# A change to a kernel

A Trainium2 kernel in Tile for eight cores. Each change is traced through the code before it is run; then its result is given, and at the end why.

## The inputs

From the reference program:

~~~python
kernel_name = 'mk_adaln_d1_jaxref_r8_377d10'
_drawn_inputs = setup_float32
def setup_float32(seed: int=0):
    np.random.seed(seed)
    _w = jnp.asarray
    def _L0_attn_setup():
        import jax, jax.numpy as jnp
        import numpy as np
        B, T, C = (4, 512, 128)
        key = jax.random.key(0)
        x = jax.random.normal(key, (B, T, C), dtype=jnp.float32)
        return {'x': x}
    _L0_attn_in = _L0_attn_setup()
    def _L0_ffn_setup():
        import jax, jax.numpy as jnp
        import numpy as np
        B, SEQ, D, E, F = (4, 128, 128, 8, 512)
        CAPACITY = 2
        key = jax.random.key(0)
        ks = jax.random.split(key, 8)
        x = jax.random.normal(ks[0], (B, SEQ, D), jnp.float32)
        gate_weight = jax.random.normal(ks[1], (E, D), jnp.float32) * 0.006
        W1 = jax.random.normal(ks[2], (E, D, F), jnp.float32) * (1.0 / np.sqrt(D))
        b1 = jnp.zeros((E, F), jnp.float32)
        W2 = jax.random.normal(ks[3], (E, F, D), jnp.float32) * (1.0 / np.sqrt(F))
        b2 = jnp.zeros((E, D), jnp.float32)
        Ws1 = jax.random.normal(ks[4], (D, F), jnp.float32) * (1.0 / np.sqrt(D))
        bs1 = jnp.zeros((F,), jnp.float32)
        Ws2 = jax.random.normal(ks[5], (F, D), jnp.float32) * (1.0 / np.sqrt(F))
        bs2 = jnp.zeros((D,), jnp.float32)
        return {'x': x, 'gate_weight': gate_weight, 'W1': W1, 'b1': b1, 'W2': W2, 'b2': b2, 'Ws1': Ws1, 'bs1': bs1, 'Ws2': Ws2, 'bs2': bs2}
    _L0_ffn_in = _L0_ffn_setup()
    _L0_c = _w((lambda *s: np.random.randn(*s).astype(np.float32) * 0.05)(2, 128))
    _L0_wmod = _w((lambda *s: np.random.randn(*s).astype(np.float32) * 0.05)(128, 6 * 128) * 128 ** (-0.5))
    _d = {'L0_attn_x': _L0_attn_in['x'], 'L0_ffn_gate_weight': _L0_ffn_in['gate_weight'], 'L0_ffn_W1': _L0_ffn_in['W1'], 'L0_ffn_b1': _L0_ffn_in['b1'], 'L0_ffn_W2': _L0_ffn_in['W2'], 'L0_ffn_b2': _L0_ffn_in['b2'], 'L0_ffn_Ws1': _L0_ffn_in['Ws1'], 'L0_ffn_bs1': _L0_ffn_in['bs1'], 'L0_ffn_Ws2': _L0_ffn_in['Ws2'], 'L0_ffn_bs2': _L0_ffn_in['bs2'], 'L0_c': _L0_c, 'L0_wmod': _L0_wmod}
    _x0 = _d['L0_attn_x']
    _d['L0_attn_x'] = jax.random.normal(jax.random.fold_in(jax.random.key(0), 1), (2, 2048, 128), dtype=_x0.dtype)
    del _x0
    return _d
def setup_float32(seed=0):
    import zlib
    import numpy as np
    out = dict(_drawn_inputs(seed))
    spreads = {'L0_ffn_b1': (0.0, 2.0),
     'L0_ffn_b2': (0.0, 0.8),
     'L0_ffn_bs1': (0.0, 0.515),
     'L0_ffn_bs2': (0.0, 0.34)}
    factors = {}
    for name, (base, spread) in spreads.items():
        noise = np.random.default_rng([zlib.crc32(name.encode()), seed]).standard_normal(out[name].shape)
        drawn = base * np.exp(spread * noise) if base else spread * noise
        out[name] = jnp.asarray(drawn.astype(out[name].dtype))
    for name, factor in factors.items():
        out[name] = (out[name] * factor).astype(out[name].dtype)
    return out
def setup_inputs():
    return {k: jnp.asarray(v).astype(jnp.bfloat16) for k, v in setup_float32(0).items()}
~~~

## The kernel

This version passes the check below.

~~~python
import numpy as np
import ml_dtypes
from concourse import mybir
import concourse.bass as bass
AF = mybir.ActivationFunctionType
ALU = mybir.AluOpType
AX = mybir.AxisListType
F32 = mybir.dt.float32
BF = mybir.dt.bfloat16
I16 = mybir.dt.int16
T = 512
KTOP = 8192.0
D = 128
E = 8
ALPHA = 0.25
RG = [list(range(8))]
def input_shard_spec():
    return {
        "L0_attn_x": ("core_a", ("core_b", "hbm"), None),
        "L0_c": ("core_a", None),
    }
def _tables():
    bf = ml_dtypes.bfloat16
    p = np.arange(128)
    caus = np.zeros((8, 128, 8, 128), np.float32)
    pref = np.zeros((8, 33, 4, 128), np.float32)
    pref[:, 32] = 1.0
    for r in range(8):
        for j in range(4):
            inv = 1.0 / (512 * (r % 4) + 4 * p + j + 1.0)
            caus[r, :, j, :] = (p[:, None] <= p[None, :]) * inv[None, :]
            caus[r, :, 4 + j, :] = (p[:, None] < p[None, :]) * inv[None, :]
            for s in range(8):
                if s // 4 == r // 4 and s < r:
                    pref[r, s, j, :] = inv
    f32c = np.zeros((128, 196), np.float32)
    f32c[:, :128] = np.eye(128) - 1.0 / 128
    f32c[:, 128:160] = np.repeat(np.eye(32), 4, axis=0)
    f32c[:, 160:192] = np.repeat(np.arange(32)[:, None] > np.arange(32)[None, :], 4, axis=0)
    f32c[:, 192:196] = np.arange(128)[:, None] % 4 == np.arange(4)[None, :]
    cst = np.zeros((128, 520), np.uint16)
    cst[:, :392] = f32c.view(np.uint16)
    cst[:, 392:] = np.eye(128).astype(bf).view(np.uint16)
    return (caus.reshape(8, 128, 1024).astype(bf), pref.reshape(8, 33, 512).astype(bf), cst.view(bf))
def kernel(tc, ins, outs):
    nc = tc.nc
    ET = mybir.EngineType
    caus_np, pref_np, cst_np = _tables()
    caus_d = nc.inline_tensor(caus_np, "tab_caus")
    pref_d = nc.inline_tensor(pref_np, "tab_pref")
    cst_d = nc.inline_tensor(cst_np, "tab_cst")
    with tc.sbuf_pool(name="sb", bufs=1) as sb, tc.sbuf_pool(name="wk", bufs=4) as wk, \
            tc.psum_pool(name="psb", bufs=2) as psb, tc.psum_pool(name="psy", bufs=2) as psy, \
            tc.psum_pool(name="psa", bufs=1) as psa, tc.psum_pool(name="psm", bufs=1) as psm:
        slots = sb.tile([8, 128], BF, name="slots")
        hall = [sb.tile([128, 8, 32], F32, name=f"hall{k}") for k in range(2)]
        every = [sb.tile([128, 8, n * D], BF, name=f"every{k}") for k, n in enumerate((2, 2))]
        with tc.collective(replica_groups=RG, shared_outs=[t[:] for t in (slots, *hall, *every)], sems=6) as cc:
            with tc.manual_schedule(engines={ET.PE, ET.DVE, ET.Activation, ET.SP, ET.Pool}):
                _body(tc, cc, ins, outs, (caus_d, pref_d, cst_d), sb, wk, psb, psy, psa, psm, slots, hall, every)
class _Plan:
    LAT = {"PE": 0.2, "ACT": 0.15, "DVE": 0.13, "Pool": 0.15, "SP": 0.1}
    AHEAD = {"PE": 0.2, "ACT": 0.1, "DVE": 0.3, "Pool": 1.2, "SP": 0.0}
    def __init__(self):
        self.ops = {}
    def add(self, name, eng, dur, prio, fn, deps=(), t0=0.0, tail=0.0):
        assert name not in self.ops
        self.ops[name] = dict(eng=eng, dur=dur, prio=prio, fn=fn, deps=list(deps), t0=t0, tail=tail)
    def run(self):
        left, end, free, order = dict(self.ops), {}, {e: 0.0 for e in self.LAT}, []
        while left:
            best = None
            for eng in self.LAT:
                cand = []
                for n, o in left.items():
                    if o["eng"] == eng and all(d in end for d in o["deps"]):
                        r = o["t0"]
                        for d in o["deps"]:
                            p = self.ops[d]
                            same = p["eng"] == eng and eng in ("PE", "ACT", "Pool") and not p["tail"]
                            r = max(r, end[d] + p["tail"] + (0.0 if same else self.LAT[p["eng"]]))
                        cand.append((max(r, free[eng]), n, o))
                if not cand:
                    continue
                first = min(c[0] for c in cand)
                s, n, o = min((c for c in cand if c[0] <= first + (self.AHEAD[eng] if c[2]["prio"] < 0 else 0.0)),
                              key=lambda c: (c[2]["prio"], c[0]))
                if best is None or s < best[0]:
                    best = (s, n, o)
            s, n, o = best
            end[n] = s + o["dur"]
            free[o["eng"]] = end[n]
            order.append((s, len(order), n))
            del left[n]
        for s, _, n in sorted(order):
            self.ops[n]["fn"]()
        return order
def _after(tc, later, earlier):
    tc.add_manual_dep(later.ins, earlier.ins.name,
                      mybir.DependencyInfo(mybir.DependencyClass.Sync, mybir.DependencyReason.DATA),
                      reason="keep the DMA queues free for the exchange")
def _body(tc, cc, ins, outs, tabs, sb, wk, psb, psy, psa, psm, slots, hall, every):
    nc = tc.nc
    V, S, P, G = nc.vector, nc.scalar, nc.tensor, nc.gpsimd
    x, c, wmod = ins["L0_attn_x"], ins["L0_c"], ins["L0_wmod"]
    caus_d, pref_d, cst_d = tabs
    sem_x, sem_h0, sem_h1, *sem_o = cc.sems
    xt = sb.tile([128, 4, D], BF, name="xt")
    nc.sync.dma_start(out=xt[:], in_=x[0].rearrange("(p j) d -> p j d", j=4))
    cT = sb.tile([128, 1], BF, name="cT")
    nc.scalar.dma_start(out=cT[:], in_=c[:, :].rearrange("o d -> d o"))
    wm = sb.tile([128, 768], BF, name="wm")
    nc.sync.dma_start(out=wm[:], in_=wmod[:, :])
    b1 = sb.tile([128, 4, 512], BF, name="b1")
    G.memset(b1[:].rearrange("p e f -> p (e f)").bitcast(F32), 0.0)
    eps = sb.tile([128, 1], F32, name="eps")
    V.memset(eps[:], 1e-5)
    pre = sb.tile([128, 1], F32, name="pre")
    S.activation(out=pre[:], in_=eps[:], func=AF.Gelu_apprx_tanh)
    ones = sb.tile([128, 512], BF, name="ones")
    V.memset(ones[:], 1.0)
    tiny = sb.tile([128, 1], F32, name="tiny")
    V.memset(tiny[:], 1e-30)
    sg8 = sb.tile([33, 128], BF, name="sg8")
    V.memset(sg8[:], 0.0)
    gw = sb.tile([8, D], BF, name="gw")
    cst = sb.tile([128, 520], BF, name="cst")
    nc.sync.dma_start(out=cst[:], in_=cst_d[:, :])
    nc.sync.dma_start(out=gw[:], in_=ins["L0_ffn_gate_weight"][:, :])
    f32c = cst[:, 0:392].bitcast(F32)
    ident = cst[:, 392:520]
    w1 = [sb.tile([128, n, 512], BF, name=f"w1_{i}") for i, n in enumerate((1, 4, 2, 2))]
    w2 = [sb.tile([128, n, 4, D], BF, name=f"w2_{i}") for i, n in enumerate((1, 4, 4))]
    w1x = lambda e: w1[0][:, 0] if e == 0 else (w1[1][:, e - 1] if e < 5 else w1[2 + (e - 5) // 2][:, (e - 5) % 2])
    w2x = lambda e: w2[0][:, 0] if e == 0 else w2[1 + (e - 1) // 4][:, (e - 1) % 4]
    nc.sync.dma_start(out=w1[2][:], in_=ins["L0_ffn_W1"][4:6].rearrange("e d f -> d e f"))
    pid = nc.sync.partition_id()
    caus = sb.tile([128, 1024], BF, name="caus")
    nc.sync.dma_start(out=caus[:], in_=caus_d[bass.ds(pid, 1), :, :].rearrange("o p f -> (o p) f"))
    pref = sb.tile([33, 512], BF, name="pref")
    nc.sync.dma_start(out=pref[:], in_=pref_d[bass.ds(pid, 1), :, :].rearrange("o p f -> (o p) f"))
    nc.sync.dma_start(out=w1[3][:], in_=ins["L0_ffn_W1"][6:8].rearrange("e d f -> d e f"))
    G.dma_start(out=b1[0:1], in_=ins["L0_ffn_b1"][4:8, :].unsqueeze(0))
    b1t = sb.tile([128, 5, 4], BF, name="b1t")
    nc.scalar.dma_start(out=b1t[:, 0], in_=ins["L0_ffn_bs1"][:].rearrange("(p c) -> p c", c=4))
    nc.scalar.dma_start(out=b1t[:, 1:5], in_=ins["L0_ffn_b1"][0:4, :].rearrange("e (p c) -> p e c", c=4))
    b1c = sb.tile([128, 5, 4], F32, name="b1c")
    alpha = sb.tile([128, 1], F32, name="alpha")
    G.memset(alpha[:], ALPHA)
    iot = sb.tile([128, 32, 4], I16, name="iot")
    G.iota(iot[:], pattern=[[1, 32], [0, 4]], base=0, channel_multiplier=0)
    b2 = sb.tile([33, D], BF, name="b2")
    G.memset(b2[:], 0.0)
    gT = sb.tile([33, 4, 128], BF, name="gT")
    G.memset(gT[:].rearrange("p j t -> p (j t)").bitcast(F32), 0.0)
    G.memset(gT[32:33], 1.0)
    ones32 = sb.tile([128, 128], BF, name="ones32")
    V.memset(ones32[:], 1.0 / (128 * ALPHA))
    onesf = sb.tile([32, 128], F32, name="onesf")
    V.memset(onesf[:], 1.0)
    acc = psa.tile([128, 4, D], F32, name="acc")
    for _ in range(5):
        P.matmul(acc[:], ones[:, 0:128], ones[:], start=True, stop=True)
    st1 = sb.tile([128, 4, 6], F32, name="st1")
    mv1 = sb.tile([128, 4, 2], F32, name="mv1")
    rs1 = sb.tile([128, 2, 4], F32, name="rs1")
    th = sb.tile([128, 1], F32, name="th")
    hc = sb.tile([128, 1], F32, name="hc")
    sil = sb.tile([128, 1], F32, name="sil")
    parts = sb.tile([128, 3], BF, name="parts")
    S.activation(out=th[:], in_=cT[:], func=AF.Tanh, scale=0.5)
    V.bn_stats(out=st1[:, 0], in_=xt[:, 0])
    V.tensor_scalar(out=hc[:], in0=cT[:], scalar1=0.5, scalar2=None, op0=ALU.mult)
    V.scalar_tensor_tensor(out=sil[:], in0=th[:], scalar=1.0, in1=hc[:], op0=ALU.add, op1=ALU.mult)
    V.bn_stats(out=st1[:, 1], in_=xt[:, 1])
    V.tensor_copy(out=parts[:, 0:1], in_=sil[:])
    V.bn_stats(out=st1[:, 2], in_=xt[:, 2])
    V.tensor_tensor(out=parts[:, 1:2], in0=sil[:], in1=parts[:, 0:1], op=ALU.subtract)
    rem = sb.tile([128, 1], F32, name="rem")
    V.tensor_tensor(out=rem[:], in0=sil[:], in1=parts[:, 0:1], op=ALU.subtract)
    V.bn_stats(out=st1[:, 3], in_=xt[:, 3])
    V.tensor_tensor(out=parts[:, 2:3], in0=rem[:], in1=parts[:, 1:2], op=ALU.subtract)
    for j in range(4):
        V.bn_aggr(out=mv1[:, j], in_=st1[:, j])
    S.activation(out=rs1[:, 0], in_=mv1[:, :, 1], func=AF.Sqrt, bias=eps[:], scale=1.0)
    modp = psy.tile([128, 512], F32, name="modp", tag="y")
    for k in range(2):
        P.matmul(modp[:, 0:384], parts[:, k:k + 1].broadcast_to([128, 128]), wm[:, 0:384], start=k == 0, stop=False,
                 skip_group_check=True)
    P.matmul(modp[:, 256:384], parts[:, 2:3].broadcast_to([128, 128]), wm[:, 256:384], start=False, stop=True,
             skip_group_check=True)
    colp = psm.tile([128, 512], F32, name="colp", tag="m")
    for i, base in enumerate((384, 512)):
        for k in range(3):
            P.matmul(colp[:, i:i + 1], wm[:, base:base + 128], parts[:, k:k + 1], start=k == 0, stop=k == 2)
    for k in range(3):
        P.matmul(colp[:, 256:384], parts[:, k:k + 1].broadcast_to([128, 128]), wm[:, 640:768], start=k == 0, stop=k == 2)
    gtp = psy.tile([128, 8], BF, name="gtp", tag="y")
    P.transpose(gtp[:], gw[:], ident[0:8, 0:8])
    gtc = sb.tile([128, 8], BF, name="gtc")
    S.activation(out=gtc[:], in_=gtp[:], func=AF.Copy)
    P.matmul(acc[:], ident, xt[:], start=True, stop=False, skip_group_check=True)
    def gain(bank, name, dt):
        g2 = bank[:, 256:384]
        ab = sb.tile([128, 128], F32, name=name + "a")
        S.activation(out=ab[:], in_=g2, func=AF.Abs)
        sg = sb.tile([128, 128], F32, name=name + "s")
        S.activation(out=sg[:], in_=g2, func=AF.Sign, bias=tiny[:])
        g = sb.tile([128, 128], dt, name=name)
        return g, lambda: V.scalar_tensor_tensor(out=g[:], in0=ab[:], scalar=0.25, in1=sg[:], op0=ALU.max, op1=ALU.mult)
    gab, fa = gain(modp, "ga", F32)
    cols = sb.tile([128, 3], F32, name="cols")
    V.reciprocal(out=rs1[:, 1], in_=rs1[:, 0])
    xn = sb.tile([128, 4, D], BF, name="xn")
    totp = psy.tile([128, 512], F32, name="totp", tag="y")
    def xrow(j):
        V.tensor_scalar(out=xn[:, j], in0=xt[:, j], scalar1=mv1[:, j, 0:1], scalar2=rs1[:, 1, j:j + 1],
                        op0=ALU.subtract, op1=ALU.mult)
        P.matmul(totp[0:1, 0:128], ones[:, 0:1], xn[:, j], start=j == 0, stop=j == 3)
    xrow(0)
    V.tensor_scalar(out=cols[:, 0:1], in0=colp[:, 0:1], scalar1=1.0 / (128 * ALPHA), scalar2=None, op0=ALU.mult)
    V.tensor_scalar(out=cols[:, 1:2], in0=colp[:, 1:2], scalar1=1.0, scalar2=None, op0=ALU.add)
    A16 = sb.tile([128, 128], BF, name="A16")
    V.tensor_copy(out=cols[:, 2:3], in_=colp[:, 0:1])
    w1t = sb.tile([128, 4, 512], BF, name="w1t")
    wps = [psb.tile([128, 2, 512], F32, name="wp", tag="big") for _ in range(2)]
    def trb(e):
        P.matmul(wps[(e - 5) // 2][:, (e - 5) % 2], ones32[:], b1[:, e - 5], start=True, stop=False)
    def tra(e):
        P.matmul(wps[(e - 5) // 2][:, (e - 5) % 2], A16[:], w1x(e), start=False, stop=True)
    def ev(e):
        S.activation(out=w1t[:, e - 5], in_=wps[(e - 5) // 2][:, (e - 5) % 2], func=AF.Copy)
    S.activation(out=A16[:], in_=f32c[:, 0:128], func=AF.Identity, scale=cols[:, 1:2], bias=cols[:, 0:1])
    gbb, fb = gain(colp, "gb", BF)
    xrow(1)
    trb(5)
    xrow(2)
    tra(5)
    fa()
    xrow(3)
    Gr = sb.tile([128, 128], BF, name="Gr")
    V.scalar_tensor_tensor(out=Gr[:], in0=modp[:, 128:256], scalar=1.0, in1=gab[:], op0=ALU.add, op1=ALU.mult)
    xg = sb.tile([128, 4, D], BF, name="xg")
    spread_g = Gr[:].unsqueeze(1).broadcast_to([128, 2, 128])
    V.tensor_tensor(out=xg[:, 0:2], in0=xn[:, 0:2], in1=spread_g, op=ALU.mult)
    tot = sb.tile([1, 128], BF, name="tot")
    totc = S.activation(out=tot[:], in_=totp[0:1, 0:128], func=AF.Copy)
    cc.remote_dma_broadcast_einops(slots[:], tot[:], remote_sem=sem_x, repeat="R p f -> S (R p) f")
    V.tensor_tensor(out=xg[:, 2:4], in0=xn[:, 2:4], in1=spread_g, op=ALU.mult)
    V.tensor_tensor(out=sg8[32:33], in0=modp[32:33, 0:128], in1=gab[32:33], op=ALU.mult)
    ev(5)
    late = [nc.sync.dma_start(out=w1[0][:, 0], in_=ins["L0_ffn_Ws1"][:, :]),
            nc.sync.dma_start(out=w1[1][:], in_=ins["L0_ffn_W1"][0:4].rearrange("e d f -> d e f")),
            nc.sync.dma_start(out=w2[0][:, 0], in_=ins["L0_ffn_Ws2"][:, :].rearrange("(p c) d -> p c d", c=4)),
            nc.sync.dma_start(out=w2[1][:], in_=ins["L0_ffn_W2"][0:4].rearrange("e (p c) d -> p e c d", c=4)),
            nc.sync.dma_start(out=b2[0:8], in_=ins["L0_ffn_b2"][:, :]),
            nc.sync.dma_start(out=b2[32:33], in_=ins["L0_ffn_bs2"][:].unsqueeze(0)),
            nc.sync.dma_start(out=w2[2][:], in_=ins["L0_ffn_W2"][4:8].rearrange("e (p c) d -> p e c d", c=4))]
    for d in late:
        _after(tc, d, totc)
    for i in range(4):
        for j in range(4):
            m = j if i <= j else 4 + j
            P.matmul(acc[:, j], caus[:, m * 128:(m + 1) * 128], xg[:, i], start=False, stop=False, skip_group_check=True)
    fb()
    V.tensor_copy(out=b1c[:], in_=b1t[:])
    cc.wait_inc(sem_x, 16, acquire=[slots[:]])
    V.tensor_tensor(out=sg8[0:8], in0=slots[:], in1=Gr[0:8], op=ALU.mult)
    for j in range(4):
        P.matmul(acc[:, j], pref[:, j * 128:(j + 1) * 128], sg8[:], start=False, stop=True, skip_group_check=True)
    for e in (6, 7, 8):
        trb(e)
        tra(e)
    st2 = sb.tile([128, 4, 6], F32, name="st2")
    mv2 = sb.tile([128, 4, 2], F32, name="mv2")
    rs2 = sb.tile([128, 2, 4], F32, name="rs2")
    z = sb.tile([128, 4, D], BF, name="z")
    zT = sb.tile([128, 4, 128], BF, name="zT")
    hT = sb.tile([128, 4, 128], BF, name="hT")
    zps = [psy.tile([128, 2, 128], BF, name="zp", tag="y") for _ in range(2)]
    for hf in (0, 2):
        for j in (hf, hf + 1):
            V.bn_stats(out=st2[:, j], in_=acc[:, j])
        for j in (hf, hf + 1):
            V.bn_aggr(out=mv2[:, j], in_=st2[:, j])
        S.activation(out=rs2[:, 0, hf:hf + 2], in_=mv2[:, hf:hf + 2, 1], func=AF.Sqrt, bias=eps[:], scale=1.0)
        if hf == 0:
            ev(6)
    V.reciprocal(out=rs2[:, 1, 0:2], in_=rs2[:, 0, 0:2])
    ev(7)
    nmr = sb.tile([128, 1], F32, name="nmr")
    def zrow(j):
        if j == 2:
            S.activation(out=z[:, j], in_=acc[:, j], func=AF.Identity, scale=rs2[:, 1, j:j + 1], bias=nmr[:])
        else:
            V.tensor_scalar(out=z[:, j], in0=acc[:, j], scalar1=mv2[:, j, 0:1], scalar2=rs2[:, 1, j:j + 1],
                            op0=ALU.subtract, op1=ALU.mult)
        P.transpose(zps[j // 2][:, j % 2], z[:, j], ident)
    def lift(hf):
        V.tensor_scalar(out=hT[:, 2 * hf:2 * hf + 2], in0=zps[hf][:], scalar1=cols[:, 1:2], scalar2=cols[:, 2:3],
                        op0=ALU.mult, op1=ALU.add)
    zrow(0)
    V.reciprocal(out=rs2[:, 1, 2:4], in_=rs2[:, 0, 2:4])
    V.scalar_tensor_tensor(out=nmr[:], in0=mv2[:, 2, 0:1], scalar=-1.0, in1=rs2[:, 1, 2:3], op0=ALU.mult, op1=ALU.mult)
    zrow(1)
    zrow(2)
    zrow(3)
    ev(8)
    S.activation(out=pre[:], in_=eps[:], func=AF.Gelu_apprx_tanh)
    lift(0)
    lift(1)
    for hf in range(2):
        S.activation(out=zT[:, 2 * hf:2 * hf + 2], in_=zps[hf][:], func=AF.Identity, bias=alpha[:], scale=1.0)
    w2g = sb.tile([128, 9, 4, D], BF, name="w2g")
    b2g = sb.tile([33, D], BF, name="b2g")
    plan = _Plan()
    add = plan.add
    zTf = zT[:].rearrange("p j t -> p (j t)")
    hTf = hT[:].rearrange("p j t -> p (j t)")
    w1c = lambda e, ch: (w1x(e) if e < 5 else w1t[:, e - 5]).rearrange("d (p c) -> d c p", c=4)[:, ch]
    hp_, h_, yp_ = {}, {}, {}
    ys = sb.tile([128, 4, 4, D], BF, name="ys")
    accs = [sb.tile([128, D], F32, name=f"accs{j}") for j in range(4)]
    accb = {j: sb.tile([128, D], F32, name=f"accb{j}") for j in (2, 3)}
    o = sb.tile([128, 4, D], BF, name="o")
    gate = sb.tile([128, 4, 8], F32, name="gate")
    gate16 = sb.tile([128, 4, 8], BF, name="gate16")
    units = {10 + n: [(0, 5 + n), (1, 5 + n)] for n in range(4)}
    units.update({14 + n: [(2 + n // 2, 5 + 2 * (n % 2) + i) for i in range(2)] for n in range(4)})
    members = {4: [10, 11], 5: [12, 13], 6: [14, 15], 7: [16], 8: [17]}
    bank = {u: b for b, us in members.items() for u in us}
    KEPT = (0, 1, 2, 3)
    BY_POOL = (0, 1)
    def upr(e, ch):
        if ch % 2 == 0:
            hp_[e, ch // 2] = psb.tile([128, 2, 512], F32, name="hr2", tag="big")
        P.matmul(hp_[e, ch // 2][:, ch % 2], w1c(e, ch), hTf, start=True, stop=True)
    def actr(e, ch):
        if ch == 0:
            h_[-e] = wk.tile([128, 4, 512], BF, name="hr", tag="hr", bufs=3)
        S.activation(out=h_[-e][:, ch], in_=hp_[e, ch // 2][:, ch % 2], func=AF.Gelu_apprx_tanh, bias=b1c[:, e, ch:ch + 1],
                     scale=1.0)
    def downr(e, j):
        if e and j == 0:
            yp_[e - 1] = psy.tile([128, 4, 128], F32, name="yp", tag="y")
        for ch in range(4):
            hid = h_[-e][:, ch, j * 128:j * 128 + 128]
            if e == 0:
                P.matmul(acc[:, j], hid, w2g[:, 0, ch], start=False, stop=True, skip_group_check=True)
            else:
                P.matmul(yp_[e - 1][:, j], hid, w2g[:, e, ch], start=ch == 0, stop=ch == 3)
    def up(u, part):
        if part == 0:
            hp_[u] = psb.tile([128, 2, 4, 128], F32, name="hp2", tag="big")
        (j0, e0), (j1, e1) = units[u]
        if e0 == e1:
            for ch in (2 * part, 2 * part + 1):
                P.matmul(hp_[u][:].rearrange("p a c t -> p (a c t)")[:, ch * 256:ch * 256 + 256], w1c(e0, ch),
                         zTf[:, j0 * 128:j0 * 128 + 256], start=True, stop=True)
        else:
            for ch in range(4):
                P.matmul(hp_[u][:, part, ch], w1c((e0, e1)[part], ch), zT[:, j0], start=True, stop=True)
    def act(u):
        h_[u] = wk.tile([128, 2, 4, 128], BF, name="h", tag="h")
        S.activation(out=h_[u][:], in_=hp_[u][:], func=AF.Gelu_apprx_tanh)
    def hidden(u, i, ch):
        if units[u][0][1] == units[u][1][1]:
            return h_[u][:].rearrange("p a c t -> p (a c t)")[:, ch * 256 + i * 128:ch * 256 + i * 128 + 128]
        return h_[u][:, i, ch]
    def down(u, i):
        j, e = units[u][i]
        b = bank[u]
        if b not in yp_:
            if b < 8:
                yp_[b] = (psm if b == 6 else psy).tile([128, 4, 128], F32, name="yp", tag="m" if b == 6 else "y")
            else:
                yp_[b] = psb.tile([128, 8, 128], F32, name="ypl", tag="big")
        n = members[b].index(u) * 2 + i
        for ch in range(4):
            P.matmul(yp_[b][:, n], hidden(u, i, ch), w2g[:, e, ch], start=ch == 0, stop=ch == 3)
    def gated(dst, j, e, src, first, last):
        if first == "acc":
            V.scalar_tensor_tensor(out=dst, in0=src, scalar=gate[:, j, e - 1:e], in1=acc[:, j], op0=ALU.mult, op1=ALU.add)
        elif first:
            V.tensor_scalar(out=dst, in0=src, scalar1=gate[:, j, e - 1:e], scalar2=None, op0=ALU.mult)
        else:
            V.scalar_tensor_tensor(out=o[:, j] if last else dst, in0=src, scalar=gate[:, j, e - 1:e],
                                   in1=dst, op0=ALU.mult, op1=ALU.add)
    def merge(j):
        V.tensor_tensor(out=o[:, j], in0=accs[j][:], in1=accb[j][:], op=ALU.add)
    def residual(j):
        V.tensor_tensor(out=accs[j][:], in0=accs[j][:], in1=acc[:, j], op=ALU.add)
    def pool_gate(b):
        g = gate[:, :, b:b + 1].broadcast_to([128, 4, 128])
        G.tensor_tensor(out=ys[:, b], in0=ys[:, b], in1=g, op=ALU.mult)
    def pool_add(b):
        P.matmul(acc[:], ident, ys[:, b], start=False, stop=True, skip_group_check=True)
    def keep(b, i):
        V.tensor_copy(out=ys[:, b, 2 * i:2 * i + 2], in_=yp_[b][:, 2 * i:2 * i + 2])
    def fold(e, eng):
        eng.tensor_tensor(out=w2g[:, e], in0=w2x(e), in1=gbb[:].unsqueeze(1).broadcast_to([128, 4, 128]), op=ALU.mult)
    def foldb():
        G.tensor_tensor(out=b2g[:], in0=b2[:], in1=gbb[0:33], op=ALU.mult)
    def share(k):
        j0, n = ((0, 2), (2, 1), (3, 1))[k]
        e = (every[0][:], every[1][:, :, 0:128], every[1][:, :, 128:256])[k]
        cc.remote_dma_broadcast_einops(e, o[:, j0:j0 + n].rearrange("p j d -> p (j d)"), remote_sem=sem_o[k],
                                       repeat="R p f -> S p R f")
    def store(k):
        for i in ((0,), (1, 2))[k]:
            cc.wait_inc(sem_o[i], 16, acquire=[every[k][:]])
        dst = outs[0][:, :, :].flatten_outer_dims().rearrange("(r p j) d -> p r (j d)", r=8, j=4)
        nc.sync.dma_start(out=dst[:, :, k * 256:k * 256 + 256], in_=every[k][:])
    lgp = psm.tile([128, 4, 8], F32, name="lgp", tag="m")
    for j in range(4):
        P.matmul(lgp[:, j], hT[:, j], gtc[:], start=True, stop=True)
    mx = sb.tile([128, 4], F32, name="mx")
    sh = sb.tile([128, 4, 8], F32, name="sh")
    tnh = sb.tile([128, 4, 8], F32, name="tnh")
    den = sb.tile([128, 4, 8], F32, name="den")
    ex = sb.tile([128, 4, 8], F32, name="ex")
    sm = sb.tile([128, 2, 4], F32, name="sm")
    sc = sb.tile([128, 4, 8], F32, name="sc")
    bc = lambda ap: ap.unsqueeze(2).broadcast_to([128, 4, 8])
    spread = lambda a: a[:].rearrange("p (g c) -> p g c", c=4).unsqueeze(2).broadcast_to([128, 8, 32, 4])
    iota4 = iot[:].unsqueeze(1).broadcast_to([128, 8, 32, 4])
    last = [None]
    def chain(name, eng, dur, fn, tail=0.0):
        add(name, eng, dur, -1, fn, [last[0]] if last[0] else [], tail=tail, t0=0.1)
        last[0] = name
    chain("mx", "DVE", 0.1, lambda: V.tensor_reduce(out=mx[:], in_=lgp[:], axis=AX.X, op=ALU.max))
    chain("sh", "DVE", 0.1, lambda: V.tensor_tensor(out=sh[:], in0=lgp[:], in1=bc(mx[:]), op=ALU.subtract))
    chain("tnh", "ACT", 0.12, lambda: S.activation(out=tnh[:], in_=sh[:], func=AF.Tanh, scale=0.5))
    chain("den", "DVE", 0.09, lambda: V.tensor_scalar(out=den[:], in0=tnh[:], scalar1=-1.0, scalar2=1.0, op0=ALU.mult,
                                                      op1=ALU.add))
    chain("rden", "DVE", 0.27, lambda: V.reciprocal(out=den[:], in_=den[:]))
    chain("ex", "DVE", 0.1, lambda: V.scalar_tensor_tensor(out=ex[:], in0=tnh[:], scalar=1.0, in1=den[:], op0=ALU.add,
                                                           op1=ALU.mult))
    chain("sum", "DVE", 0.1, lambda: V.reduce_sum(out=sm[:, 0], in_=ex[:], axis=AX.X))
    chain("rsum", "DVE", 0.1, lambda: V.reciprocal(out=sm[:, 1], in_=sm[:, 0]))
    u64 = sb.tile([128, 4, 8], F32, name="u64")
    uf = u64[:].rearrange("p j e -> p (j e)")
    chain("u64", "DVE", 0.1, lambda: V.scalar_tensor_tensor(out=u64[:], in0=ex[:], scalar=64.0, in1=bc(sm[:, 1]), op0=ALU.mult,
                                                            op1=ALU.mult))
    small = lambda n, dt: sb.tile([128, 32], dt, name=n)
    a0, b0, a1, b1d, a1s = (small(n, I16) for n in ("a0", "b0", "a1", "b1d", "a1s"))
    f0, f1, f2, hi, w_ = (small(n, F32) for n in ("f0", "f1", "f2", "hi", "w_"))
    hot = [sb.tile([128, 8, 32, 4], BF, name=f"hot{k}") for k in range(4)]
    c32 = sb.tile([128, 1], F32, name="c32")
    c1 = sb.tile([128, 1], F32, name="c1")
    thr = sb.tile([128, 1], F32, name="thr")
    off = lambda name, dur, fn, dep: add(name, "DVE", dur, 0.5, fn, dep)
    sts = V.scalar_tensor_tensor
    chain("a0", "DVE", 0.09, lambda: V.tensor_scalar(out=a0[:], in0=uf, scalar1=-0.5, scalar2=31.0, op0=ALU.add, op1=ALU.min))
    chain("f0", "DVE", 0.1, lambda: V.tensor_tensor(out=f0[:], in0=uf, in1=a0[:], op=ALU.subtract))
    chain("hot0", "DVE", 0.6, lambda: V.tensor_tensor(out=hot[0][:], in0=spread(a0), in1=iota4, op=ALU.is_equal))
    chain("b0", "DVE", 0.09, lambda: V.tensor_scalar(out=b0[:], in0=f0[:], scalar1=32.0, scalar2=-0.5, op0=ALU.mult, op1=ALU.add))
    chain("hot1", "DVE", 0.6, lambda: V.tensor_tensor(out=hot[1][:], in0=spread(b0), in1=iota4, op=ALU.is_ge))
    off("f1", 0.1, lambda: sts(out=f1[:], in0=f0[:], scalar=32.0, in1=b0[:], op0=ALU.mult, op1=ALU.subtract), ["hot1"])
    off("hi", 0.1, lambda: sts(out=hi[:], in0=a0[:], scalar=32.0, in1=b0[:], op0=ALU.mult, op1=ALU.add), ["hot1"])
    off("a1", 0.09, lambda: V.tensor_scalar(out=a1[:], in0=f1[:], scalar1=31.0, scalar2=-0.5, op0=ALU.mult, op1=ALU.add), ["f1"])
    off("f2", 0.1, lambda: sts(out=f2[:], in0=f1[:], scalar=31.0, in1=a1[:], op0=ALU.mult, op1=ALU.subtract), ["a1"])
    off("w_", 0.1, lambda: sts(out=w_[:], in0=hi[:], scalar=32.0, in1=a1[:], op0=ALU.mult, op1=ALU.add), ["a1", "hi"])
    off("b1d", 0.09, lambda: V.tensor_scalar(out=b1d[:], in0=f2[:], scalar1=32.0, scalar2=-0.5, op0=ALU.mult, op1=ALU.add),
        ["f2"])
    off("hot3", 0.6, lambda: V.tensor_tensor(out=hot[3][:], in0=spread(b1d), in1=iota4, op=ALU.is_ge), ["b1d"])
    off("sc", 0.09, lambda: V.tensor_scalar(out=sc[:], in0=u64[:], scalar1=1.0 / 64, scalar2=None, op0=ALU.mult), ["hot1"])
    def rank(k, more=()):
        diag = sb.tile([128, 32, 4], F32, name=f"diag{k}")
        hist = sb.tile([128, 32], F32, name=f"hist{k}")
        hs = sb.tile([128, 32], F32, name=f"hs{k}")
        ge = sb.tile([32, 32], F32, name=f"ge{k}")
        na = sb.tile([32, 1], F32, name=f"na{k}")
        ps = {}
        sem = (sem_h0, sem_h1)[k]
        def count():
            ps["h"] = psm.tile([128, 32, 4], F32, name="hp", tag="m")
            for i in range(8):
                P.matmul(ps["h"][:], hot[2 * k][:, i], hot[2 * k + 1][:, i], start=i == 0, stop=i == 7)
        def cumul():
            ps["c"] = psm.tile([32, 32], F32, name="cp", tag="m")
            P.matmul(ps["c"][:], f32c[:, 128:160], hs[:], start=True, stop=False)
            P.matmul(ps["c"][:], f32c[:, 160:192], hs[:, 0:1].broadcast_to([128, 32]), start=False, stop=True)
        def cell():
            ps["n"] = psm.tile([128, 1], F32, name="np_", tag="m")
            P.matmul(ps["n"][:], onesf[:], na[:], start=True, stop=True)
        def send():
            cc.remote_dma_broadcast_einops(hall[k][:], hist[:], remote_sem=sem, repeat="R p f -> S p R f")
            cc.wait_inc(sem, 16, acquire=[hall[k][:]])
        chain(f"count{k}", "PE", 0.53, count)
        plan.ops[f"count{k}"]["deps"] += list(more)
        chain(f"diag{k}", "DVE", 0.2, lambda: V.tensor_tensor(
            out=diag[:], in0=ps["h"][:], in1=f32c[:, 192:196].unsqueeze(1).broadcast_to([128, 32, 4]), op=ALU.mult))
        chain(f"hist{k}", "DVE", 0.2, lambda: V.reduce_sum(out=hist[:], in_=diag[:], axis=AX.X))
        chain(f"send{k}", "Pool", 0.1, send, tail=0.8)
        chain(f"hs{k}", "DVE", 0.34, lambda: V.reduce_sum(out=hs[:], in_=hall[k][:].rearrange("a s b -> a b s"), axis=AX.X))
        chain(f"cumul{k}", "PE", 0.24, cumul)
        chain(f"ge{k}", "DVE", 0.1, lambda: V.tensor_scalar(out=ge[:], in0=ps["c"][:], scalar1=KTOP, scalar2=None,
                                                            op0=ALU.is_ge, op1=ALU.add, accum_out=na[:]))
        chain(f"cell{k}", "PE", 0.24, cell)
        return ps
    ps0 = rank(0)
    chain("c32", "DVE", 0.07, lambda: V.tensor_scalar(out=c32[:], in0=ps0["n"][:], scalar1=-1.0, scalar2=32.0, op0=ALU.add,
                                                      op1=ALU.mult))
    chain("a1s", "DVE", 0.15, lambda: V.tensor_scalar(out=a1s[:], in0=w_[:], scalar1=c32[:], scalar2=31.0, op0=ALU.subtract,
                                                      op1=ALU.min))
    chain("hot2", "DVE", 0.6, lambda: V.tensor_tensor(out=hot[2][:], in0=spread(a1s), in1=iota4, op=ALU.is_equal))
    plan.ops["a1s"]["deps"].append("w_")
    ps1 = rank(1, ["hot3"])
    off("c1", 0.07, lambda: V.tensor_scalar(out=c1[:], in0=c32[:], scalar1=1.0 / 1024, scalar2=-1.0 / (32 * 992), op0=ALU.mult,
                                            op1=ALU.add), ["c32"])
    chain("thr", "DVE", 0.07, lambda: V.tensor_scalar(out=thr[:], in0=ps1["n"][:], scalar1=1.0 / (32 * 992), scalar2=c1[:],
                                                      op0=ALU.mult, op1=ALU.add))
    plan.ops["thr"]["deps"] += ["c1", "sc"]
    chain("gate", "DVE", 0.16, lambda: sts(out=gate[:], in0=u64[:], scalar=thr[:], in1=sc[:], op0=ALU.is_ge, op1=ALU.mult))
    chain("gate16", "DVE", 0.09, lambda: V.tensor_copy(out=gate16[:], in_=gate[:]))
    gTp_ = {}
    def gturn():
        gTp_[0] = psm.tile([8, 4, 128], BF, name="gTp", tag="m")
        for j in range(4):
            P.transpose(gTp_[0][:, j], gate16[:, j], ident)
    def bias_e():
        for j in range(4):
            P.matmul(acc[:, j], gT[:, j], b2g[:], start=False, stop=True, skip_group_check=True)
    chain("gturn", "PE", 0.3, gturn)
    chain("gTc", "DVE", 0.33, lambda: V.tensor_copy(out=gT[0:8], in_=gTp_[0][:]))
    chain("bias_e", "PE", 0.3, bias_e)
    for e in range(9):
        add(f"fold{e}", "Pool", 1.107, e, lambda e=e: fold(e, G))
        if e == 4:
            add("foldb", "Pool", 0.38, 4.5, foldb)
    for e in range(5):
        for ch in range(4):
            n = 2 * e + ch // 2
            dep = [f"actr{(n - 2) // 2}{2 * ((n - 2) % 2) + 1}"] if n >= 2 else []
            add(f"upr{e}{ch}", "PE", 0.262, n, lambda e=e, ch=ch: upr(e, ch), dep + ([f"upr{e}{ch - 1}"] if ch % 2 else []))
            add(f"actr{e}{ch}", "ACT", 0.571, n, lambda e=e, ch=ch: actr(e, ch),
                [f"upr{e}{ch}"] + ([f"downr{e - 3}3"] if e >= 3 and ch == 0 else []))
        for j in range(4):
            dep = [f"actr{e}{ch}" for ch in range(4)] + [f"fold{e}"] + ([f"downr{e}{j - 1}"] if j else [])
            if e >= 3 and j == 0:
                dep += [f"keep{e - 3}0", f"keep{e - 3}1"]
            add(f"downr{e}{j}", "PE", 0.265, 2 * e + 4.5, lambda e=e, j=j: downr(e, j), dep)
    big = ["actr41", "actr43"]
    for u in range(10, 18):
        for part in range(2):
            add(f"up{u}{part}", "PE", 0.262, u, lambda u=u, part=part: up(u, part), [f"up{u}0"] if part else big[-2:-1])
        add(f"act{u}", "ACT", 0.904, u, lambda u=u: act(u), [f"up{u}1"])
        big.append(f"act{u}")
        b = bank[u]
        for i in range(2):
            j, e = units[u][i]
            dep = [f"act{u}", f"fold{e}"] + ([f"down{u}0"] if i else [])
            dep += {4: ["keep20", "keep21"], 5: ["keep30", "keep31"], 6: ["gTc"], 7: ["free4"], 8: ["act16", "up171"]}[b]
            add(f"down{u}{i}", "PE", 0.265, u + 2.5, lambda u=u, i=i: down(u, i), dep)
    left = {j: [] for j in range(4)}
    pooled = []
    for b in KEPT:
        for i in range(2):
            add(f"keep{b}{i}", "DVE", 0.33, 1, lambda b=b, i=i: keep(b, i), [f"downr{b + 1}{2 * i + 1}"])
        if b in BY_POOL:
            add(f"pg{b}", "Pool", 1.0, 20 + b, lambda b=b: pool_gate(b), [f"keep{b}0", f"keep{b}1", "gate"])
            add(f"pa{b}", "PE", 0.27, 7, lambda b=b: pool_add(b), [f"pg{b}"])
            pooled.append(f"pa{b}")
        else:
            for j in range(4):
                left[j].append((b + 1, b, j, [f"keep{b}{j // 2}"]))
    for b, us in members.items():
        for m, u in enumerate(us):
            for i in range(2):
                j, e = units[u][i]
                left[j].append((e, b, 2 * m + i, [f"down{u}1"]))
        add(f"free{b}", "DVE", 0.0, 2 + b, lambda: None, [f"g{j}_{e}" for u in us for j, e in units[u]])
    prev = {}
    for j, row in left.items():
        pb = None
        whole = ["bias_e", f"downr0{j}"] + pooled
        for n, (e, b, pos, dep) in enumerate(row):
            if j < 2 and n == len(row) - 3:
                add(f"res{j}", "DVE", 0.23, 1.8 + b, lambda j=j: residual(j), [prev[j]] + whole)
                prev[j] = f"res{j}"
            side = j >= 2 and e in (4, 6, 8)
            before = pb if side else prev.get(j)
            first = "acc" if side and pb is None else n == 0
            add(f"g{j}_{e}", "DVE", 0.263, 2 + b + (3 if j >= 2 and b in KEPT else 0),
                lambda j=j, e=e, b=b, pos=pos, n=n, k=len(row), side=side, first=first: gated(
                (accb if side else accs)[j][:], j, e, ys[:, b, pos] if b in KEPT else yp_[b][:, pos], first,
                j < 2 and n == k - 1), dep + ([before] if before else ["gate"]) + (whole if first == "acc" else []))
            if side:
                pb = f"g{j}_{e}"
            else:
                prev[j] = f"g{j}_{e}"
        if j >= 2:
            add(f"mrg{j}", "DVE", 0.2, 1.5 + b, lambda j=j: merge(j), [prev[j], pb])
            prev[j] = f"mrg{j}"
    for k, js in enumerate(((0, 1), (2,), (3,))):
        add(f"share{k}", "Pool", 0.1, -1, lambda k=k: share(k), [prev[j] for j in js])
    add("store0", "SP", 0.1, 0, lambda: store(0), ["share0"])
    add("store1", "SP", 0.1, 0, lambda: store(1), ["share1", "share2"])
    plan.run()
~~~

## The check

Each version is built for the chip and then run in the instruction-level simulator with its race detector on. The run must end, and the outputs must be finite and agree with the reference within bounds. A version can fail by a data race, a semaphore race, a deadlock, NaN or inf, wrong values, a read of memory that it has not written, or a refusal by the build. The simulator fills memory that was never written with NaN and refuses most reads of bytes that still belong to an earlier tile. Tile gives a tile its slot at its first write; tiles of one tag take their slots in the order in which the code first writes them, while other ready work may be reordered; a deadlock over slots is found when the kernel is built.

## Change 1, to the kernel above

~~~diff
--- before.py
+++ after.py
@@ -145,8 +145,6 @@
     nc.scalar.dma_start(out=b1t[:, 0], in_=ins["L0_ffn_bs1"][:].rearrange("(p c) -> p c", c=4))
     nc.scalar.dma_start(out=b1t[:, 1:5], in_=ins["L0_ffn_b1"][0:4, :].rearrange("e (p c) -> p e c", c=4))
     b1c = sb.tile([128, 5, 4], F32, name="b1c")
-    alpha = sb.tile([128, 1], F32, name="alpha")
-    G.memset(alpha[:], ALPHA)
     iot = sb.tile([128, 32, 4], I16, name="iot")
     G.iota(iot[:], pattern=[[1, 32], [0, 4]], base=0, channel_multiplier=0)
     b2 = sb.tile([33, D], BF, name="b2")
@@ -199,7 +197,6 @@
     P.transpose(gtp[:], gw[:], ident[0:8, 0:8])
     gtc = sb.tile([128, 8], BF, name="gtc")
     S.activation(out=gtc[:], in_=gtp[:], func=AF.Copy)
-    P.matmul(acc[:], ident, xt[:], start=True, stop=False, skip_group_check=True)
     def gain(bank, name, dt):
         g2 = bank[:, 256:384]
         ab = sb.tile([128, 128], F32, name=name + "a")
@@ -217,11 +214,6 @@
         V.tensor_scalar(out=xn[:, j], in0=xt[:, j], scalar1=mv1[:, j, 0:1], scalar2=rs1[:, 1, j:j + 1],
                         op0=ALU.subtract, op1=ALU.mult)
         P.matmul(totp[0:1, 0:128], ones[:, 0:1], xn[:, j], start=j == 0, stop=j == 3)
-    xrow(0)
-    V.tensor_scalar(out=cols[:, 0:1], in0=colp[:, 0:1], scalar1=1.0 / (128 * ALPHA), scalar2=None, op0=ALU.mult)
-    V.tensor_scalar(out=cols[:, 1:2], in0=colp[:, 1:2], scalar1=1.0, scalar2=None, op0=ALU.add)
-    A16 = sb.tile([128, 128], BF, name="A16")
-    V.tensor_copy(out=cols[:, 2:3], in_=colp[:, 0:1])
     w1t = sb.tile([128, 4, 512], BF, name="w1t")
     wps = [psb.tile([128, 2, 512], F32, name="wp", tag="big") for _ in range(2)]
     def trb(e):
@@ -230,14 +222,21 @@
         P.matmul(wps[(e - 5) // 2][:, (e - 5) % 2], A16[:], w1x(e), start=False, stop=True)
     def ev(e):
         S.activation(out=w1t[:, e - 5], in_=wps[(e - 5) // 2][:, (e - 5) % 2], func=AF.Copy)
+    A16 = sb.tile([128, 128], BF, name="A16")
+    trb(5)
+    xrow(0)
+    trb(6)
+    V.tensor_scalar(out=cols[:, 0:1], in0=colp[:, 0:1], scalar1=1.0 / (128 * ALPHA), scalar2=None, op0=ALU.mult)
+    V.tensor_scalar(out=cols[:, 1:2], in0=colp[:, 1:2], scalar1=1.0, scalar2=None, op0=ALU.add)
+    V.tensor_copy(out=cols[:, 2:3], in_=colp[:, 0:1])
     S.activation(out=A16[:], in_=f32c[:, 0:128], func=AF.Identity, scale=cols[:, 1:2], bias=cols[:, 0:1])
     gbb, fb = gain(colp, "gb", BF)
     xrow(1)
-    trb(5)
+    P.matmul(acc[:], ident, xt[:], start=True, stop=False, skip_group_check=True)
     xrow(2)
-    tra(5)
     fa()
     xrow(3)
+    tra(5)
     Gr = sb.tile([128, 128], BF, name="Gr")
     V.scalar_tensor_tensor(out=Gr[:], in0=modp[:, 128:256], scalar=1.0, in1=gab[:], op0=ALU.add, op1=ALU.mult)
     xg = sb.tile([128, 4, D], BF, name="xg")
@@ -263,12 +262,14 @@
             m = j if i <= j else 4 + j
             P.matmul(acc[:, j], caus[:, m * 128:(m + 1) * 128], xg[:, i], start=False, stop=False, skip_group_check=True)
     fb()
+    tra(6)
+    ev(6)
     V.tensor_copy(out=b1c[:], in_=b1t[:])
     cc.wait_inc(sem_x, 16, acquire=[slots[:]])
     V.tensor_tensor(out=sg8[0:8], in0=slots[:], in1=Gr[0:8], op=ALU.mult)
     for j in range(4):
         P.matmul(acc[:, j], pref[:, j * 128:(j + 1) * 128], sg8[:], start=False, stop=True, skip_group_check=True)
-    for e in (6, 7, 8):
+    for e in (7, 8):
         trb(e)
         tra(e)
     st2 = sb.tile([128, 4, 6], F32, name="st2")
@@ -284,33 +285,24 @@
         for j in (hf, hf + 1):
             V.bn_aggr(out=mv2[:, j], in_=st2[:, j])
         S.activation(out=rs2[:, 0, hf:hf + 2], in_=mv2[:, hf:hf + 2, 1], func=AF.Sqrt, bias=eps[:], scale=1.0)
-        if hf == 0:
-            ev(6)
     V.reciprocal(out=rs2[:, 1, 0:2], in_=rs2[:, 0, 0:2])
     ev(7)
-    nmr = sb.tile([128, 1], F32, name="nmr")
+    ev(8)
+    S.activation(out=pre[:], in_=eps[:], func=AF.Gelu_apprx_tanh)
     def zrow(j):
-        if j == 2:
-            S.activation(out=z[:, j], in_=acc[:, j], func=AF.Identity, scale=rs2[:, 1, j:j + 1], bias=nmr[:])
-        else:
-            V.tensor_scalar(out=z[:, j], in0=acc[:, j], scalar1=mv2[:, j, 0:1], scalar2=rs2[:, 1, j:j + 1],
-                            op0=ALU.subtract, op1=ALU.mult)
+        V.tensor_scalar(out=z[:, j], in0=acc[:, j], scalar1=mv2[:, j, 0:1], scalar2=rs2[:, 1, j:j + 1],
+                        op0=ALU.subtract, op1=ALU.mult)
         P.transpose(zps[j // 2][:, j % 2], z[:, j], ident)
     def lift(hf):
         V.tensor_scalar(out=hT[:, 2 * hf:2 * hf + 2], in0=zps[hf][:], scalar1=cols[:, 1:2], scalar2=cols[:, 2:3],
                         op0=ALU.mult, op1=ALU.add)
     zrow(0)
     V.reciprocal(out=rs2[:, 1, 2:4], in_=rs2[:, 0, 2:4])
-    V.scalar_tensor_tensor(out=nmr[:], in0=mv2[:, 2, 0:1], scalar=-1.0, in1=rs2[:, 1, 2:3], op0=ALU.mult, op1=ALU.mult)
     zrow(1)
     zrow(2)
     zrow(3)
-    ev(8)
-    S.activation(out=pre[:], in_=eps[:], func=AF.Gelu_apprx_tanh)
     lift(0)
     lift(1)
-    for hf in range(2):
-        S.activation(out=zT[:, 2 * hf:2 * hf + 2], in_=zps[hf][:], func=AF.Identity, bias=alpha[:], scale=1.0)
     w2g = sb.tile([128, 9, 4, D], BF, name="w2g")
     b2g = sb.tile([33, D], BF, name="b2g")
     plan = _Plan()
@@ -330,7 +322,7 @@
     members = {4: [10, 11], 5: [12, 13], 6: [14, 15], 7: [16], 8: [17]}
     bank = {u: b for b, us in members.items() for u in us}
     KEPT = (0, 1, 2, 3)
-    BY_POOL = (0, 1)
+    BY_POOL = (0, 1, 2)
     def upr(e, ch):
         if ch % 2 == 0:
             hp_[e, ch // 2] = psb.tile([128, 2, 512], F32, name="hr2", tag="big")
@@ -541,6 +533,10 @@
             if e >= 3 and j == 0:
                 dep += [f"keep{e - 3}0", f"keep{e - 3}1"]
             add(f"downr{e}{j}", "PE", 0.265, 2 * e + 4.5, lambda e=e, j=j: downr(e, j), dep)
+    for hf in range(2):
+        add(f"zt{hf}", "DVE", 0.33, 0.6, lambda hf=hf: V.tensor_scalar(
+            out=zT[:, 2 * hf:2 * hf + 2], in0=zps[hf][:], scalar1=ALPHA, scalar2=None, op0=ALU.add), t0=1.5)
+        plan.ops["downr10"]["deps"].append(f"zt{hf}")
     big = ["actr41", "actr43"]
     for u in range(10, 18):
         for part in range(2):
@@ -581,7 +577,7 @@
                 prev[j] = f"res{j}"
             side = j >= 2 and e in (4, 6, 8)
             before = pb if side else prev.get(j)
-            first = "acc" if side and pb is None else n == 0
+            first = "acc" if side and pb is None else not side and j not in prev
             add(f"g{j}_{e}", "DVE", 0.263, 2 + b + (3 if j >= 2 and b in KEPT else 0),
                 lambda j=j, e=e, b=b, pos=pos, n=n, k=len(row), side=side, first=first: gated(
                 (accb if side else accs)[j][:], j, e, ys[:, b, pos] if b in KEPT else yp_[b][:, pos], first,
~~~

### Trace

1. Hunks in order.
 - `alpha` and its Pool memset go.
 - The `start=True` matmul of `ident` and `xt` into `acc` leaves its early place.
 - `xrow(0)`, the `cols` writes and `A16` move below `trb`/`tra`/`ev`. `trb(5)` now comes first, `trb(6)` follows `xrow(0)`, `acc` restarts after `xrow(1)`, and `tra(5)` follows `xrow(3)` (`wps[0]`, tag `big`).
 - `tra(6)` and `ev(6)` follow the causal matmuls, and the later loop covers 7 and 8.
 - The mid-loop `ev(6)`, `nmr`, the ScalarE `zrow(2)` and the ScalarE writes of `zT` go; `ev(8)` and the Gelu preload move earlier.
 - `BY_POOL` gains 2.
 - `zt0` and `zt1` on DVE write `zT` from `zps` (tag `y`) inside the plan, with an edge into `downr10`.
 - `first` changes for the gated sums.

2. Removed names. Does anything still read `alpha` or `nmr`? `alpha[:]` was read only in the deleted `zT` activation, and `nmr` only in the `j == 2` branch. `ALPHA` is the module constant 0.25 and stays defined. No wait or semaphore leaves with these blocks.

3. Moved `acc` start. The five warm-up matmuls write `acc` with `start=True`. Then comes the identity matmul over all 512 columns, now between `xrow(1)` and `xrow(2)`. The causal matmuls, `start=False`, are issued after `xrow(3)` and after `Gr` exists. No accumulating write falls before the identity start, and `totp` is a tile of another bank. Matmuls keep program order on TensorE, per the Trainium skill's TensorE page. The sum is the same.

4. `wps`. Each tile is [128,2,512] F32, 4 KiB, two banks. e=5 has index (0,0), e=6 (0,1), e=7 (1,0), e=8 (1,1). Both `trb(5)` and `trb(6)` open with `start=True` before either is closed. Does one clear the other's bits? The Trainium skill's PSUM page limits the clear to the 2 KiB bank of the output, and these are two banks. `tra(5)` and `tra(6)`, `start=False`, then add. `ev(5)` reads bank 0 after `tra(5)` and `ev(6)` reads bank 1 after `tra(6)`; Tile orders each pair.

5. Operands of the moved matmuls. `trb(5)` reads `ones32` (DVE memset, earlier) and `b1[:,0]` (Pool memset, then a DMA into partition 0, both earlier). `tra(5)` and `tra(6)` read `w1[2]`, indices 0 and 1, loaded by an early SP DMA that is not in `late`. So PE does not wait there for `totc`, which itself waits for `xrow(3)`: no cycle. `A16` is written by ScalarE from `cols[:,0:2]`, both written just above; `tra(5)` comes later. `A16` and the closures are defined before the calls.

6. `totp` slot. Tag `y` has two slots: `modp`, `gtp`, then `totp`. `gtp`'s last reader is the `gtc` copy, issued before `xrow(0)`. `modp` is read later by `Gr` and `sg8[32:33]`, but `totp` can use the slot of `gtp`, with the order of first writes unchanged. `zps` follow after both are read.

7. ScalarE order. `ev(6)` waits for `tra(6)`, behind the causal matmuls, which need `xg` from DVE. DVE's earlier instructions need only `gab`'s Abs and Sign, already issued. `ev(8)` waits for `tra(8)`, issued before the statistics. The two square roots are issued ahead of `ev(7)`, so nothing DVE needs for `zrow` sits behind them. No circular wait. `zrow(2)` now uses `mv2[:,2,0:1]` and `rs2[:,1,2:3]`; the second reciprocal is issued after `zrow(0)` and before `zrow(2)`.

8. `zt`. Operands: bf16 PSUM in [128,2,128], bf16 SBUF out, one immediate. VectorE may read PSUM at any dtype, and the output is SBUF. The value z + 0.25 matches the removed bias. Could `up` read `zT` before `zt` is emitted? `up100` depends on `actr41`; `actr41` needs `upr41`, which needs `upr40`, which needs `actr31`; that chain does not by itself reach `zt`. Correction by another path: `upr41` also depends on `upr40` only, so `actr40` must be checked.

9. `actr40` depends on `downr13`, and `downr13` reaches `downr10`, which needs `zt0` and `zt1`. `up100` waits for `actr41`, not `actr40`. Both are on ACT with prio 8 and `actr41` could be picked first only if `downr13` were late in the plan. But `actr41` calls `actr(4,1)`, which needs `h_[-4]` from `actr40`; equal prio is broken by earliest start. By the model, ACT reaches e=4 after 16 × 0.571 ≈ 9.1 µs. DVE's chain runs to about 3.5, then the `off` work of prio 0.5 takes about 1.3. `send0` leaves a gap of about 0.9 plus latencies, and `zt` (prio 0.6) goes ahead of every `keep` (prio 1). So `zt` falls near 5 to 7 µs, `downr13` about 1 µs after `downr10`, before 9.1. `actr40` therefore precedes `actr41`, and `zT` is written before `up100`.

10. Slots of `y`. `yp_[0]` is first written in `downr10`, after both readers of each `zps` (`lift`, `zt`) are emitted by the new edge. `yp_[1]` in `downr20` has prio 8.5 against 6.5 for `downr10` and needs e=2's activations; both `zps` are free by then. No allocation sits ahead of its release.

11. `BY_POOL` with b=2. `pg2` multiplies `ys[:,2]` (e=3) by `gate[:,:,2:3]`, which is index e−1. Operands are SBUF only, legal on GpSimd. `pg2` waits for `keep20`, `keep21` and `gate`; `pa2` adds into `acc`, and `left` no longer receives e=3, so it is counted once. `whole` is built after `pooled` is complete, so `res0`, `res1`, `g2_4` and `g3_4` follow `pa2`. The extra bf16 rounding equals that of b=0 and 1.

12. Rows by hand. j=0: e=4,5,6,7,8, length 5. `g0_4` has `first` True and writes `accs[0]`; `res0` comes at n=2; `g0_8` at n=4 writes `o`. j=2: e=4 is side with `pb` None, so `accb[2]` is written from `acc`. e=5 has n=1: does it read an unwritten `accs[2]`? `not side and j not in prev` is True, so `tensor_scalar` writes it, after `gate`. e=6 adds to `accb`, 7 to `accs`, 8 to `accb`; `mrg2` sums. j=3 is alike. No name `g*_3` is referenced.

13. Can the later residual block? `g0_6` waits for `res0`, so `free4` and bank 7 wait for `pa2`. Slots of `h` (4): `act14` needs unit 10's downs, which hang on `keep20`, `keep21` and `fold5`; `act16` needs unit 12's, on `keep30`, `keep31`. None waits for `gate` or `pa2`. `down10` has prio 12.5, ahead of `up140` at 14, and `act14` comes over 3 µs after `act10`. That closes by the modelled times.

14. Forecast. No fault was found. The riskiest access is `up` reading `zT`, now written inside the plan; `plan.ops["downr10"]["deps"].append(f"zt{hf}")`, through `downr13` into `actr40`, covers it. The residual risk is plan order over slots. A pass is expected.

Verdict before the run: it passes the check (chance of passing: 88 in 100).

### Result

The version passed the check.

## Why change 1 passed

A near version read memory that it had not written, or went out of bounds:

~~~text
concourse.bass_interp.WorkerFailure: Worker process crashed during simulation: 1 (exit code 1), 2 (exit code 1), 3 (exit code 1), 4 (exit code 1), 5 (exit code 1), 6 (exit code 1), 7 (exit code 1), 8 (exit code 1)
Worker 1 raised RuntimeError: Attempt to read data for sbuf tensor accs2_343 (id: 71) accessed memory that's uninitialized
(The other workers' errors are in this exception's `raised`, and on stderr.)
~~~

From that version to this one:

~~~diff
--- before.py
+++ after.py
@@ -578,5 +578,5 @@
             side = j >= 2 and e in (4, 6, 8)
             before = pb if side else prev.get(j)
-            first = "acc" if side and pb is None else n == 0
+            first = "acc" if side and pb is None else not side and j not in prev
             add(f"g{j}_{e}", "DVE", 0.263, 2 + b + (3 if j >= 2 and b in KEPT else 0),
                 lambda j=j, e=e, b=b, pos=pos, n=n, k=len(row), side=side, first=first: gated(
~~~

The easiest place to break is the first write of `accs[2]` and `accs[3]`. With `BY_POOL = (0, 1, 2)`, the loop over `KEPT` puts only b=3, which is e=4, into `left`. Row 2 is therefore e=4,5,6,7,8.

At n=0, e=4 is a side term. `pb` is None, so `first` is `"acc"` and it writes `accb[2]`. At n=1, e=5 is the first term for `accs[2]`.

The near version used `n == 0`, which is False there. `gated` then took its last branch, whose `in1=dst` reads `accs[2]` before any write. The message names `accs2_343` as uninitialized. The message gives no instruction; in the code `g2_5` is the first to touch `accs[2]`, and `g2_7` and `mrg2` come after it.

This version uses `not side and j not in prev`. That is True for e=5, so `tensor_scalar` writes `accs[2]`, and e=7 then adds to it. Row 3 has the same shape. Rows 0 and 1 have no side terms, so both tests agree.

In the original kernel `n == 0` was safe: `BY_POOL = (0, 1)` left e=3, which is not a side term, at n=0.

The deciding rule, that the first term of an accumulator that nothing has written before must write it without reading it, comes from the code and the message. The simulator's pass settles nothing about a chip.

The trace in hindsight. Step 12 decided it: it ran row 2, asked whether e=5 reads an unwritten `accs[2]`, and closed on the line that differs.

Step 7 is false in "need only `gab`'s Abs and Sign": DVE also waits for ScalarE's tanh (`th`) and square root (`rs1[:, 0]`). Both are issued earlier, so its conclusion stands.

Step 8 is false in "`upr41` also depends on `upr40` only": n=8 also gives it `actr31`.

Step 9's "DVE's chain runs to about 3.5" is false: durations through `hist0` sum to 3.49, but `t0` and sixteen `LAT` edges add 2.27, giving about 5.76 in the model. Its "near 5 to 7" misses `zt0`, which the model starts at about 4.37, as soon as `hot1` ends. Its conclusion that `zT` is written before `up100` rests on estimated times; the pass settles it for this schedule.

Step 6's reuse of the slot of `gtp` and step 13's slot order also rested on assumed placement or modelled times. The pass settles that the build found no slot deadlock.

To carry over. When a change removes a term from a list whose rows feed two accumulators, rerun each row and check that the first term of each accumulator that nothing has written before writes it without reading; position 0 in the row is not that test.
